# A change to a kernel

A Trainium2 kernel in Tile. Each change is traced through the code before it is run; then its result is given, and at the end why.

## The inputs

From the reference program:

~~~python
kernel_name = 'mk_prb_d2_jaxref_r8_d4d57d'
~~~

The reference program's inputs, by name, type and shape:

~~~text
L0_attn_X: float32 [8, 256, 128]
L0_attn_ln_g: float32 [128]
L0_attn_ln_b: float32 [128]
L0_attn_W_up1: float32 [256, 128]
L0_attn_conv_w: float32 [256, 1, 4]
L0_attn_conv_b: float32 [256]
L0_attn_W_ll: float32 [288, 256]
L0_attn_b_ll: float32 [288]
L0_attn_A_log: float32 [256, 16]
L0_attn_W_up2: float32 [256, 128]
L0_attn_W_down: float32 [128, 256]
L0_attn_b_down: float32 [128]
L0_ffn_Wr: float32 [128, 8]
L0_ffn_W1: float32 [8, 128, 512]
L0_ffn_b1: float32 [8, 512]
L0_ffn_W2: float32 [8, 512, 128]
L0_ffn_b2: float32 [8, 128]
L1_attn_Wq: float32 [8, 16, 16]
L1_attn_Wk: float32 [8, 16, 16]
L1_attn_Wv: float32 [8, 16, 16]
L1_attn_W1: float32 [128, 128]
L1_attn_W2: float32 [128, 128]
L1_attn_gn_w: float32 [128]
L1_attn_gn_b: float32 [128]
L1_ffn_Wr: float32 [128, 16]
L1_ffn_br: float32 [16]
L1_ffn_W1: float32 [16, 128, 512]
L1_ffn_b1: float32 [16, 512]
L1_ffn_W2: float32 [16, 512, 128]
L1_ffn_b2: float32 [16, 128]
~~~

## The kernel

This version passes the check below. Parts that the changes do not touch are left out, as marked.

~~~python
from contextlib import ExitStack
import concourse.bass as bass
import concourse.tile as tile
from concourse import mybir
from concourse.masks import make_identity
from concourse._compat import with_exitstack
F32 = mybir.dt.float32
I32 = mybir.dt.int32
BF16 = mybir.dt.bfloat16
AF = mybir.ActivationFunctionType
ALU = mybir.AluOpType
AX = mybir.AxisListType
PSUM = bass.MemoryType.PSUM
P = 128
NB = 8
L = 256
NT = NB * L
NC = NT // P
DM = 128
D = 256
ND = D // P
N = 16
K = 4
E0 = 8
CAP = 512
NS = CAP // P
LO = 32
HI = CAP // LO
DI = 512
NH = DI // P
E1 = 16
HEADS = 8
HD = DM // HEADS
EPS = 1e-5
BLK = 512
NBLK = NT // BLK
NG = 4
EXP_LN = 6
PADL = L + K - 1
SB = 3
BK = 64
T1 = 2 * NT // P + E1 - 1
ROW1 = DM + 2
WB = DI + NH * DM + NH
EDGES = L // BK - 1
CROW = 32
BCW = CROW + N
FRONT = 11
@with_exitstack
def block_kernel(ctx: ExitStack, tc: tile.TileContext, a: dict, out: bass.AP):
    nc = tc.nc
    def bc(ap, axis, n):
        shape = list(ap.shape)
        shape.insert(axis, n)
        return ap.unsqueeze(axis).to_broadcast(shape)
    const = ctx.enter_context(tc.tile_pool(name="const", bufs=1))
    dram = ctx.enter_context(tc.tile_pool(name="dram", bufs=1, space=bass.MemoryType.DRAM))
    xn_d = dram.tile([NT, DM + E0], F32, name="xn_d")
    acc_d = dram.tile([NT, DM], F32, name="acc_d")
    xs_d = dram.tile([T1 * P, ROW1], F32, name="xs_d")
    C_d = dram.tile([NB, N * L], F32, name="C_d")
    y_d = dram.tile([2 * NT + T1 * P, DM], F32, name="y_d")
    ident = const.tile([P, P], F32, name="ident")
    make_identity(nc, ident)
    ones = const.tile([P, P], F32, name="ones")
    nc.gpsimd.memset(ones, 1.0)
    triu = const.tile([P, P], F32, name="triu")
    nc.gpsimd.affine_select(
        out=triu, in_=ones, compare_op=ALU.is_gt, fill=0.0, base=0,
        pattern=[[1, P]], channel_multiplier=-1,
    )
    eye = const.tile([P, BK], F32, name="eye")
    nc.vector.tensor_reduce(
        eye, ident.rearrange("p (r j) -> p j r", j=BK), AX.X, ALU.add
    )
    step = const.tile([P, BK], F32, name="step")
    nc.vector.tensor_copy(step, eye)
    nc.vector.tensor_sub(step[:, 1:], step[:, 1:], eye[:, 0 : BK - 1])
    less = const.tile([P, BLK // BK], F32, name="less")
    nc.vector.tensor_scalar(less, eye[:, 0 : BLK // BK], -1.0, None, ALU.mult)
    ones_b = const.tile([P, P], BF16, name="ones_b")
    nc.vector.tensor_copy(ones_b, ones)
    triu_b = const.tile([P, P], BF16, name="triu_b")
    nc.vector.tensor_copy(triu_b, triu)
    eps_t = const.tile([P, 1], F32, name="eps_t")
    nc.gpsimd.memset(eps_t, EPS)
    iota_i = const.tile([P, P], I32, name="iota_i")
    nc.gpsimd.iota(iota_i, pattern=[[1, P]], base=0, channel_multiplier=0)
    iota_f = const.tile([P, P], F32, name="iota_f")
    nc.vector.tensor_copy(iota_f, iota_i)
    tok_i = const.tile([P, 2, NC], I32, name="tok_i")
    nc.gpsimd.iota(tok_i[:, 0, :], pattern=[[0, NC]], base=0, channel_multiplier=NC)
    nc.gpsimd.iota(tok_i[:, 1, :], pattern=[[1, NC]], base=0, channel_multiplier=0)
    tok_f = const.tile([P, 2, NC], F32, name="tok_f")
    nc.vector.tensor_copy(tok_f, tok_i)
    runs = const.tile([P, E0, NC], F32, name="runs")
    nc.gpsimd.memset(runs, 1.0)
    nc.gpsimd.memset(runs[:, :, 0:1], 0.0)
    runs1 = const.tile([P, E1, NC], F32, name="runs1")
    nc.gpsimd.memset(runs1, 1.0)
    nc.gpsimd.memset(runs1[:, :, 0:1], 0.0)
    zrow = const.tile([P, DM + 1], F32, name="zrow")
    nc.gpsimd.memset(zrow, 0.0)
    free_i = const.tile([P, T1], I32, name="free_i")
    nc.gpsimd.iota(free_i, pattern=[[P, T1]], base=2 * NT, channel_multiplier=1)
    xs_v = xs_d.rearrange("(t p) d -> p t d", p=P)
    unused = []
    rev_i = const.tile([P, E1], I32, name="rev_i")
    nc.gpsimd.iota(rev_i, pattern=[[-1, E1]], base=E1, channel_multiplier=0)
    rev_f = const.tile([P, E1], F32, name="rev_f")
    nc.vector.tensor_copy(rev_f, rev_i)
    def load(name, shape, src=None, pool=const):
        t = pool.tile(shape, F32, name=name + "_sb")
        tf = t.rearrange("p a b -> p (a b)") if src is not None and len(src.shape) < len(shape) else t
        nc.sync.dma_start(tf, a[name] if src is None else src)
        return t
    mid = ctx.enter_context(tc.tile_pool(name="mid", bufs=1))
    ypr = mid.tile([P, NC, DM], F32, name="ypr")
    def order(i, j):
        tc.add_manual_dep(
            i.ins, j.ins.name,
            mybir.DependencyInfo(mybir.DependencyClass.NoSync, mybir.DependencyReason.DATA),
            reason="order",
        )
    def after_all(i, *groups):
        for g in groups:
            for j in g:
                tc.add_manual_dep(
                    i.ins, j.ins.name,
                    mybir.DependencyInfo(mybir.DependencyClass.Sync, mybir.DependencyReason.DATA),
                    reason="rows by index",
                )
    with ExitStack() as l0:
        ET = mybir.EngineType
        l0.enter_context(tc.manual_schedule(engines={ET.PE, ET.Activation, ET.DVE, ET.Pool}))
        main = l0.enter_context(tc.tile_pool(name="main", bufs=1))
        ps_u = l0.enter_context(tc.tile_pool(name="ps_u", bufs=2, space=PSUM))
        ps_y = l0.enter_context(tc.tile_pool(name="ps_y", bufs=1, space=PSUM))
        ps_m = l0.enter_context(tc.tile_pool(name="ps_m", bufs=2, space=PSUM))
        py = ps_y.tile([P, 2, 2 * L], F32, name="py")
        pyv = py[:, :, 0:L].rearrange("p i (d l) -> p i d l", d=ND)
        tab = py[:, 0, L:]
        def bank(name, shape):
            return ps_m.tile(shape, F32, name=name, tag="m")
        def exp_and_ln():
            nc.scalar.add_instruction(
                mybir.InstLoadActFuncSet(
                    name=nc.get_next_instruction_name(), act_func_set_id=EXP_LN, ins=[], outs=[]
                )
            )
        dg = main.tile([P, ND, N, BK], F32, name="dg")
        sc = main.tile([P, E0, NC], F32, name="sc")
        XnT = main.tile([P, NB, PADL], F32, name="XnT")
        wcv = main.tile([P, K, D], F32, name="wcv")
        An = main.tile([P, ND, N], F32, name="An")
        rA = main.tile([P, ND, N], F32, name="rA")
        def load0(*args):
            return load(*args, pool=main)
        x = main.tile([P, NC, DM], F32, name="x", tag="c8")
        xv = a["x"].rearrange("(c p) d -> p c d", p=P)
        for q in range(4):
            nc.sync.dma_start(x[:, 4 * q : 4 * q + 4, :], xv[:, 4 * q : 4 * q + 4, :])
        alog = load0("alog", [P, ND, N], a["alog"].rearrange("(c p) n -> p c n", p=P))
        wup1 = load0("wup1", [P, D])
        conv_w = main.tile([P, K, D], F32, name="conv_w", tag="Cb", bufs=3)
        nc.sync.dma_start(
            conv_w.rearrange("p k d -> p (k d)"),
            a["conv_w"].rearrange("k d -> (k d)").partition_broadcast(P),
        )
        ln_g = load0("ln_g", [P, 1])
        ln_b = load0("ln_b", [P, 1])
        wr0 = load0("wr0", [P, E0])
        conv_b = load0("conv_b", [P, ND])
        NK = (1 << SB) - 1
        bits = main.tile([P, 30 // SB, NK], I32, name="bits")
        nc.sync.dma_start(
            bits.rearrange("p a b -> p (a b)"),
            a["bits"].rearrange("a b -> (a b)").partition_broadcast(P),
        )
        wup2 = load0("wup2", [P, D])
        wll = load0("wll", [P, ND, D + BCW], a["wll"].rearrange("(c p) e -> p c e", p=P))
        bll_d = load0("bll_d", [P, ND])
        bll_bc = load0("bll_bc", [BCW, 1])
        bdown = load0("bdown", [P, DM], a["bdown"].partition_broadcast(P))
        b1_0 = load0("b1_0", [P, E0, NH])
        wdown = main.tile([P, ND, 2, DM], F32, name="wdown_sb")
        for j in range(2):
            nc.sync.dma_start(
                wdown[j * BK : (j + 1) * BK],
                a["wdown"].rearrange("(c i p) e -> p c i e", p=BK, i=2),
            )
        b2x = load0("b2x", [P, NB, DM])
        st = main.tile([P, NC, 6], F32, name="st")
        mv = main.tile([P, NC, 2], F32, name="mv")
        sd = main.tile([P, NC], F32, name="sd")
        exp_and_ln()
        nc.scalar.activation(An, alog, AF.Exp)
        nc.scalar.activation(sd[:, 0:1], eps_t, AF.Sqrt)
        nc.gpsimd.memset(XnT[:, :, 0 : K - 1], 0.0)
        for c in range(NC):
            if c == 8:
                nc.vector.tensor_scalar(An, An, -1.0, None, ALU.mult)
                nc.vector.reciprocal(rA, An)
            nc.vector.bn_stats(st[:, c, :], x[:, c, :])
            nc.vector.bn_aggr(mv[:, c, :], st[:, c, :])
        nc.scalar.activation(sd, mv[:, :, 1], AF.Sqrt, bias=eps_t)
        for dc in range(ND):
            for n in range(0, N, 8):
                nc.gpsimd.tensor_tensor(
                    dg[:, dc, n : n + 8], bc(eye, 1, 8), bc(rA[:, dc, n : n + 8], 2, BK), ALU.mult
                )
        nc.gpsimd.tensor_tensor(wcv, bc(wup1, 1, K), conv_w, ALU.mult)
        rs = main.tile([P, NC], F32, name="rs")
        nc.vector.reciprocal(rs, sd)
        vi = main.tile([P, NC], F32, name="vi")
        nc.vector.tensor_mul(vi, mv[:, :, 1], rs)
        nc.vector.tensor_mul(vi, vi, rs)
        nc.scalar.activation(vi, vi, AF.Sqrt, bias=eps_t)
        nm = main.tile([P, NC], F32, name="nm")
        nc.vector.scalar_tensor_tensor(nm, mv[:, :, 0], -1.0, rs, ALU.mult, ALU.mult)
        xn = main.tile([P, NC, DM], F32, name="xn", tag="d8")
        xh = main.tile([P, NC, DM], F32, name="xh", tag="a8")
        def normalize(c):
            nc.vector.tensor_scalar(
                xn[:, c, :], x[:, c, :], mv[:, c, 0:1], rs[:, c : c + 1], ALU.subtract, ALU.mult
            )
        normalize(0)
        nc.vector.reciprocal(vi, vi)
        rv = main.tile([P, NC], F32, name="rv")
        nc.vector.tensor_mul(rv, rs, vi)
        nc.vector.tensor_mul(nm, nm, vi)
        xnT = main.tile([P, NT], F32, name="xnT", tag="b8")
        pts = {}
        def transposes(h, lo, src, nm_):
            if lo == 0:
                pts[h, nm_] = ps_u.tile([P, 8, P], F32, name=f"pt_{nm_}{h}", tag="u")
            for j in range(lo, lo + 4):
                nc.tensor.transpose(pts[h, nm_][:, j, :], src[:, 8 * h + j, :], ident)
        for h in range(2):
            for g in range(2):
                q = 2 * h + g
                cols = slice(q * BLK, (q + 1) * BLK)
                for c in range(4 * q, 4 * q + 4):
                    nc.scalar.activation(
                        xh[:, c, :], x[:, c, :], AF.Identity,
                        bias=nm[:, c : c + 1], scale=rv[:, c : c + 1],
                    )
                    if c:
# ... lines 249 to 251 left out
                nc.scalar.activation(
                    XnT[:, 2 * q : 2 * q + 2, K - 1 :],
                    pts[h, "xh"][:, 4 * g : 4 * g + 4, :].rearrange("p (b j) l -> p b (j l)", j=2),
                    AF.Identity, bias=ln_b, scale=ln_g,
                )
                nc.vector.tensor_copy(
                    xnT[:, cols], pts[h, "xn"][:, 4 * g : 4 * g + 4, :].rearrange("p j l -> p (j l)")
                )
        xn_dv = xn_d.rearrange("(p c) d -> p c d", p=P)
        nc.sync.dma_start(xn_dv[:, :, 0:DM], xn)
        xm = {}
        gate, delta, xT, BT, xE = {}, {}, {}, {}, {}
        def front(q):
            cols = slice(q * BLK, (q + 1) * BLK)
            win = slice(2 * q, 2 * q + 2)
            xq = main.tile([P, ND, BLK], F32, name=f"xm{q}", tag="xm", bufs=2)
            gq = main.tile([P, 2, ND, 2, P], F32, name=f"gate{q}", tag="gate", bufs=2)
            xm[q], gate[q] = xq, gq
            for dc in range(ND):
                for h in range(2):
                    pu = bank(f"pu{dc}_{h}_{q}", [P, L])
                    for k in range(K):
                        nc.tensor.matmul(
                            pu, wcv[:, k, dc * P : (dc + 1) * P], XnT[:, 2 * q + h, k : k + L],
                            start=(k == 0), stop=(k == K - 1),
                        )
                    nc.scalar.activation(
                        xq[:, dc, h * L : (h + 1) * L], pu, AF.Silu if q == 0 else AF.Identity,
                        bias=conv_b[:, dc : dc + 1],
                    )
                    yield
            for i in range(2):
                pg = bank(f"pg{i}_{q}", [P, ND, 2, P])
                for dc in range(ND):
                    for j in range(2):
                        nc.tensor.matmul(
                            pg[j * BK : (j + 1) * BK, dc],
                            wup2[:, dc * P + i * BK : dc * P + (i + 1) * BK],
                            XnT[:, win, K - 1 + j * P : K - 1 + (j + 1) * P],
                            start=True, stop=True,
                        )
                if q == 0:
                    nc.scalar.activation(gq[:, i], pg, AF.Silu)
                else:
                    nc.scalar.copy(gq[:, i], pg)
            yield
            if q:
                for f in (
                    xq.rearrange("p d l -> p (d l)"), gq.rearrange("p i d b l -> p (i d b l)")
                ):
                    nc.scalar.activation(f, f, AF.Silu)
            exp_and_ln()
            dq = main.tile([P, ND, BLK], F32, name=f"delta{q}", tag="delta", bufs=2)
            z = main.tile([P, ND, BLK], F32, name=f"z{q}", tag="z")
            w = main.tile([P, ND, BLK], F32, name=f"w{q}", tag="w")
            delta[q] = dq
            for dc in range(ND):
                pd = bank(f"pd{dc}_{q}", [P, BLK])
                for kc in range(ND):
                    nc.tensor.matmul(
                        pd, wll[:, kc, dc * P : (dc + 1) * P], xq[:, kc, :],
                        start=(kc == 0), stop=(kc == ND - 1),
                    )
                nc.scalar.activation(dq[:, dc, :], pd, AF.Relu, bias=bll_d[:, dc : dc + 1])
                nc.scalar.activation(z[:, dc, :], pd, AF.Abs, bias=bll_d[:, dc : dc + 1])
                yield
            nc.scalar.activation(z, z, AF.Exp, scale=-1.0)
            nc.scalar.activation(w, z, AF.Identity, bias=ones[:, 0:1])
            pb = bank(f"pbc{q}", [BCW, BLK])
            for kc in range(ND):
                nc.tensor.matmul(
                    pb, wll[:, kc, D:], xq[:, kc, :], start=(kc == 0), stop=(kc == ND - 1)
                )
            BC = main.tile([BCW, BLK], F32, name=f"BC{q}", tag="BC")
            nc.scalar.activation(BC, pb, AF.Identity, bias=bll_bc)
            CB = main.tile([N, BLK], F32, name=f"CB{q}", tag="CB")
            nc.scalar.copy(CB, BC[CROW:])
            nc.sync.dma_start(
                C_d[2 * q : 2 * q + 2].rearrange("b (n l) -> n b l", l=L),
                BC[CROW:, :].rearrange("n (b l) -> n b l", l=L),
            )
            yield
            nc.vector.tensor_mul(CB, CB, BC[0:N])
            nc.vector.scalar_tensor_tensor(z, w, -1.0, z, ALU.add, ALU.subtract)
            nc.scalar.activation(w, w, AF.Ln)
            BTq = main.tile([P, 8, N + 2], F32, name=f"BT{q}", tag="BT", bufs=2)
            BT[q] = BTq
            pbt = bank(f"pbt{q}", [P, 8, N + 2])
            own = [(slice(0, BK), slice(2, N + 2)), (slice(BK, P), slice(0, N))]
            for rows, at in own:
                for j in range(8):
                    nc.tensor.matmul(
                        pbt[rows, j, at], BC[0:N, j * BK : (j + 1) * BK], ident[0:N, 0:N],
                        start=True, stop=True,
                    )
            for rows, at in own:
                nc.scalar.copy(BTq[rows, :, at], pbt[rows, :, at])
            pe = bank(f"pe{q}", [P, D + N])
            ends = [slice(r * BK, r * BK + BLK // BK) for r in range(2)]
            at = slice(BK - 1, L - BK, BK)
            for kc in range(ND + 1):
                for rows in ends:
                    xw = (xq[:, kc] if kc < ND else BC[0:N])[:, BK - 1 :: BK]
                    nc.tensor.matmul(
                        pe[rows, kc * P : min((kc + 1) * P, D + N)], xw,
                        ident if kc < ND else ident[0:N, 0:N], start=True, stop=True,
                    )
            xe = main.tile([P, D + N], F32, name=f"xe{q}", tag="xe", bufs=2)
            be = main.tile([P, 2, N, EDGES], F32, name=f"be{q}", tag="be", bufs=2)
            for rows in ends:
                nc.scalar.copy(xe[rows], pe[rows])
            for rows in ends:
                nc.gpsimd.tensor_tensor(
                    be[rows],
                    bc(less[rows].rearrange("p (b e) -> p b e", b=2)[:, :, 0:EDGES], 2, N),
                    bc(xe[rows, D:], 1, 2).unsqueeze(3).to_broadcast([BLK // BK, 2, N, EDGES]),
                    ALU.mult,
                )
            xE[q] = xe, be
            for i in range(2):
                px = bank(f"pxT{q}_{i}", [P, 2, D])
                for c in range(2):
                    for kc in range(ND):
                        nc.tensor.transpose(
                            px[:, c, kc * P : (kc + 1) * P],
                            xq[:, kc, (2 * i + c) * P : (2 * i + c + 1) * P], ident,
                        )
                b = 2 * q + i
                xTb = main.tile([P, 2, D], F32, name=f"xT{b}", tag="xT", bufs=3)
                xSb = main.tile([P, 2, D], F32, name=f"xS{b}", tag="xS", bufs=3)
                nc.scalar.copy(xTb, px)
                nc.sync.dma_start(xSb[0:BK], xTb[BK:P])
                nc.sync.dma_start(xSb[BK:P], xTb[0:BK])
                xT[b] = xTb, xSb
                if i == 0:
                    nc.gpsimd.tensor_sub(dq, dq, z)
                    yield
            nc.vector.tensor_add(dq, dq, w)
            complete.add(q)
            yield
            if q == 0:
                pr = bank("prA", [N, D])
                for dc in range(ND):
                    nc.tensor.transpose(pr[:, dc * P : (dc + 1) * P], rA[:, dc, :], ident)
# ... lines 396 to 408 left out
        rAT = main.tile([N, D], F32, name="rAT")
        idx = main.tile([P, E0, NS], I32, name="idx")
        gs = main.tile([P, E0, NS], F32, name="gs")
        GT = main.tile([P, P], F32, name="GT")
# ... lines 413 to 416 left out
        def small(name, dt=F32, **kw):
            return main.tile([P, E0, NC], dt, name=name, **kw)
        def search():
            for i in range(30 // SB):
# ... lines 421 to 423 left out
                ge = main.tile([P, NK, E0, NC], BF16, name=f"ge{i}", tag="ge")
# ... lines 425 to 427 left out
                cp = main.tile([P, NK, E0], BF16, name=f"cp{i}", tag="cp", bufs=2)
# ... lines 429 to 436 left out
                keep = main.tile([P, NK, E0], I32, name=f"keep{i}", tag="keep", bufs=2)
                nc.vector.tensor_scalar(keep, pc, CAP - 0.5, None, ALU.is_ge)
                m = main.tile([P, E0], I32, name=f"m{i}", tag="m", bufs=2)
# ... lines 440 to 444 left out
            def before(v, inc, tag):
                pp = bank(f"pp_{tag}", [P, E0, NC])
                ppf = pp.rearrange("p e c -> p (e c)")
                nc.tensor.matmul(ppf, triu, v.rearrange("p e c -> p (e c)"), start=True, stop=False)
                nc.tensor.matmul(ppf, ones, inc.rearrange("p e c -> p (e c)"), start=False, stop=True)
                return pp
            def runs_before(v, tag):
                inc = small(f"inc_{tag}", tag="inc")
                nc.vector.tensor_tensor_scan(
                    inc.rearrange("p e c -> p (e c)"), runs.rearrange("p e c -> p (e c)"),
                    v.rearrange("p e c -> p (e c)"), 0.0, ALU.mult, ALU.add,
                )
                nc.vector.tensor_sub(inc, inc, v)
                return inc
# ... lines 459 to 463 left out
            cgt = main.tile([P, E0], F32, name="cgt")
# ... lines 465 to 470 left out
            room = main.tile([P, E0], F32, name="room")
# ... lines 472 to 477 left out
            G = main.tile([P, 2, NB, E0], F32, name="G", tag="rr")
# ... lines 479 to 499 left out
        def select(e):
            ol = main.tile([P, NC, LO], BF16, name=f"ol{e}", tag="ol")
# ... lines 502 to 504 left out
            oh = main.tile([P, NC, HI], F32, name=f"oh{e}", tag="oh")
# ... lines 506 to 508 left out
            rr = main.tile([P, NC, 2, HI], BF16, name=f"rr{e}", tag="rr")
# ... lines 510 to 518 left out
            tk = main.tile([P, 2, NS], I32, name=f"tk{e}", tag="tk", bufs=2)
# ... lines 520 to 524 left out
            xg = main.tile([P, NS, DM + E0], F32, name=f"xg{e}", tag="xg", bufs=2)
# ... lines 526 to 536 left out
            if e % 4 == 0:
                XgT[e // 4] = main.tile(
# ... lines 539 to 558 left out
        def experts():
            w12 = {}
            def weights(e):
                w1 = main.tile([P, DI], F32, name=f"w1_{e}", tag="w1", bufs=2)
                nc.sync.dma_start(w1, a["w1_0"][e])
                w2 = main.tile([P, NH, DM], F32, name=f"w2_{e}", tag="w2", bufs=2)
                nc.sync.dma_start(w2, a["w2_0"][e].rearrange("(c p) m -> p c m", p=P))
                w12[e] = w1, w2
            weights(0)
            late = None
            for e in range(E0):
# ... lines 570 to 572 left out
                ht = main.tile([P, NH, CAP], F32, name=f"ht{e}", tag=("c8", "d8")[e % 2])
# ... lines 574 to 592 left out
                for s in range(NS):
# ... lines 594 to 599 left out
                    oc = main.tile([P, DM], F32, name=f"oc{e}_{s}", tag="oc", bufs=4)
# ... lines 601 to 608 left out
        PER = len(units) // NB
        Bd, Cb, pys, U, ab, hh = {}, {}, {}, {}, {}, {}
        def spread_c(b, g):
            t = main.tile([P, NG, L], F32, name=f"Cb{b}_{g}", tag="Cb", bufs=3)
            nc.sync.dma_start(
                t.rearrange("p n l -> p (n l)"),
                C_d[b, g * NG * L : (g + 1) * NG * L].partition_broadcast(P),
            )
            Cb[b, g] = t
        def spread_b(b, g):
            t = main.tile([P, 4, 2, BK], F32, name=f"Bd{b}_{g}", tag="Bd", bufs=3)
            j = 4 * (b % 2)
            engine = nc.gpsimd if 4 * b + g < 6 else nc.vector
            for i in range(2):
                w = slice(2 * i, 2 * i + 2)
                engine.tensor_tensor(
                    t[:, w], step.unsqueeze(1).unsqueeze(1).to_broadcast([P, 2, 2, BK]),
                    bc(BT[b // 2][:, j + 2 * i : j + 2 * i + 2, NG * g + 2 : NG * g + 4], 3, BK),
                    ALU.mult,
                )
            Bd[b, g] = t
        def x_times_b(k):
            b, g, dc = units[k]
            U[k] = ps_u.tile([P, NG, L], F32, name=f"u{k}", tag="u")
            for c in range(2):
                for half in range(2):
                    for r in range(2):
                        rows = slice(r * BK, (r + 1) * BK)
                        t0 = c * P + half * BK
                        nc.tensor.matmul(
                            U[k][:, 2 * r : 2 * r + 2, t0 : t0 + BK],
                            xT[b][r ^ half][rows, c, dc * P : (dc + 1) * P],
                            Bd[b, g][rows, 2 * c + half],
                            start=(c == 0 and half == 0), stop=False,
                        )
            for r in range(2):
                rows = slice(r * BK, r * BK + BLK // BK)
                n = NG * g + 2 * r
                nc.tensor.matmul(
                    U[k][:, 2 * r : 2 * r + 2, BK:L:BK], xE[b // 2][0][rows, dc * P : (dc + 1) * P],
                    xE[b // 2][1][rows, b % 2, n : n + 2, :], start=False, stop=True,
                )
        def decays(k):
            b, g, dc = units[k]
            assert b // 2 in complete
            ab[k] = main.tile([P, NG, L], F32, name=f"ab{k}", tag="ab", bufs=3)
            for n in range(NG):
                nc.scalar.activation(
                    ab[k][:, n, :], delta[b // 2][:, dc, (b % 2) * L : (b % 2 + 1) * L], AF.Exp,
                    scale=An[:, dc, g * NG + n : g * NG + n + 1],
                )
        def steps(k):
            hh[k] = main.tile([P, NG, L], F32, name=f"h{k}", tag="h", bufs=4)
            for n in range(NG):
                i = nc.vector.tensor_tensor_scan(
                    hh[k][:, n, :], U[k][:, n, :], ab[k][:, n, :], 0.0, ALU.add, ALU.mult
                )
            return i
        def times_c(k, w):
            b, g, dc = units[k]
            nc.gpsimd.tensor_mul(hh[k][:, w], hh[k][:, w], Cb[b, g][:, w])
        def sums(k):
            b, g, dc = units[k]
            assert b // 2 in surplus
            for n in range(-1 if g == 0 else 0, NG):
                for i, j in ((0, 0), (1, 1), (0, 1), (1, 0)):
                    rows, cols = slice(i * BK, (i + 1) * BK), slice(j * BK, (j + 1) * BK)
                    if n < 0:
                        w, t0 = eye[rows, :], (b % 2) * L + j * P
                        src = xm[b // 2][rows, dc, t0 : t0 + P]
                    else:
                        w, src = dg[rows, dc, g * NG + n, :], hh[k][rows, n, j * P : (j + 1) * P]
                    nc.tensor.matmul(
                        pyv[cols, i, dc, :], w, src, start=(n < 0 and dc == 0),
                        stop=(k % PER == PER - 1 and n == NG - 1),
                    )
        def gated(b):
            t = gate[b // 2][:, :, :, b % 2, :]
            nc.vector.tensor_mul(t, pyv, t)
        def down(b):
            po = [bank(f"pyo{b}_{j}", [P, DM]) for j in range(2)]
            for d in range(ND):
                for i in range(2):
                    for j in range(2):
                        rows = slice(j * BK, (j + 1) * BK)
                        nc.tensor.matmul(
                            po[j], gate[b // 2][rows, i, d, b % 2, :], wdown[rows, d, i, :],
                            start=(d == 0 and i == 0), stop=False,
                        )
            for j in range(2):
                rows = slice(j * BK, (j + 1) * BK)
                nc.tensor.matmul(po[j], GT[rows, :], b2x[rows, b, :], start=False, stop=True)
            for j in range(2):
                nc.scalar.copy(ypr[:, 2 * b + j, :], po[j])
        pl = bank("pl", [P, NC, E0])
        for c in range(NC):
            nc.tensor.matmul(
                pl[:, c, :], xnT[:, c * P : (c + 1) * P], wr0, start=True, stop=True
            )
        mx = main.tile([P, NC], F32, name="mx")
        nc.vector.tensor_reduce(mx, pl, AX.X, ALU.max)
        ex = main.tile([P, NC, E0], F32, name="ex")
        nc.vector.tensor_tensor(ex, pl, bc(mx, 2, E0), ALU.subtract)
        exp_and_ln()
        nc.scalar.activation(ex, ex, AF.Exp)
        sm = main.tile([P, NC], F32, name="sm")
        nc.vector.tensor_reduce(sm, ex, AX.X, ALU.add)
        nc.vector.reciprocal(sm, sm)
        nc.vector.tensor_mul(ex, ex, bc(sm, 2, E0))
        nc.sync.dma_start(xn_dv[:, :, DM:], ex)
        nc.vector.tensor_copy(sc, ex.rearrange("p c e -> p e c"))
        nc.vector.memset(thr, 0)
        find = search()
        next(find)
        front0 = front(0)
        for i in range(FRONT - 1):
            next(front0)
            if i % 2 and i < 10:
                next(find)
        spread_c(0, 0)
        spread_b(0, 0)
        spread_b(0, 1)
        decays(0)
        x_times_b(0)
        decays(1)
        def base():
            for h in range(4):
                t = x[:, 4 * h : 4 * h + 4, :]
                nc.gpsimd.tensor_add(t, t, xn[:, 4 * h : 4 * h + 4, :])
                yield
                nc.gpsimd.tensor_add(t, t, bc(bdown, 1, 4))
                yield
            acc0.append(nc.sync.dma_start(acc_d.rearrange("(p c) d -> p c d", p=P), x))
        acc0 = []
        running = [front0, find, base()]
        START = {0: front(1), 16: front(2), 32: front(3)}
        SEL0 = None
        parts = 0
        chains, fronts = [], []
        chosen = 0
        PACE = 5
        work = experts()
        for k in range(len(units) + 4):
            if k in START:
                fronts = [START[k]]
                first_unit = k + 16
                running.insert(0, START[k])
            if k < len(units):
                if k >= PER + 2 and (k - 2) % PER == 0:
                    gated((k - 2) // PER - 1)
                b, g, dc = units[k]
                scanned = steps(k)
            downs = PER + 4 <= k < len(units) and (k - 4) % PER == 0
            part = None
            hidden = parts % 5 == 0 and parts // 5 in ready and not downs
            if parts % 5:
                part = next(work, None)
                parts += 1
# ... lines 767 to 777 left out
            if k + 2 < len(units):
                decays(k + 2)
                if dc == 0:
                    spread_c(*units[k + 2][0:2])
            if k + 4 < len(units) and dc == 0:
                spread_b(*units[k + 4][0:2])
            if k < len(units):
                if k >= PER + 4 and (k - 4) % PER == 0:
                    down((k - 4) // PER - 1)
            elif k == len(units) + 1:
                gated(NB - 1)
            elif k == len(units) + 2:
                down(NB - 1)
            for t in list(running):
                if t in chains and part == "hidden":
                    continue
                if t in fronts:
                    late = k + 15 - fronts.count(t) > first_unit
                    if (downs or part == "hidden") and not late:
                        continue
                    fronts.append(t)
                if next(t, 0) == 0:
                    running.remove(t)
                    if t is find:
                        SEL0 = k + 1
            if SEL0 is not None and k >= SEL0 and (k - SEL0) % PACE == 0 and chosen < E0:
                t = select(chosen)
                chains.append(t)
                next(t)
                running.append(t)
                chosen += 1
            if k == 20:
                i = nc.sync.dma_start(xs_v[:, :, 0 : DM + 1], bc(zrow, 1, T1))
                after_all(i, [scanned])
                unused.append(i)
            if k == 40:
                with nc.allow_non_contiguous_dma(reason="one word of each row"):
                    unused.append(
                        nc.sync.dma_start(xs_v[:, :, DM + 1 :], free_i.bitcast(F32).unsqueeze(2))
                    )
        for _ in work:
# ... lines 819 to 824 left out
    main = l1.enter_context(tc.tile_pool(name="main1", bufs=1))
    work = l1.enter_context(tc.tile_pool(name="work1", bufs=2))
    ps_a = l1.enter_context(tc.tile_pool(name="ps_a", bufs=6, space=PSUM))
    ps_r = l1.enter_context(tc.tile_pool(name="ps_r", bufs=2, space=PSUM))
    def bank1(name, shape):
        return ps_a.tile(shape, F32, name=name, tag="a")
    x1 = main.tile([P, NC, DM], F32, name="x1")
    accv = acc_d.rearrange("(p c) d -> p c d", p=P)
    quarter = [slice(4 * q, 4 * q + 4) for q in range(4)]
    for qs in quarter:
        after_all(nc.sync.dma_start(x1[:, qs, :], accv[:, qs, :]), added)
    wr1 = load("wr1", [P, E1])
    br1 = load("br1", [P, E1], a["br1"].partition_broadcast(P))
    wq = [load(f"wq{g}", [P, P]) for g in range(2)]
    wk = [load(f"wk{g}", [P, P]) for g in range(2)]
# ... lines 840 to 847 left out
    vz = [main.tile([P, 4, HEADS, 2 * HD], F32, name=f"vz{i}") for i in range(2)]
    for t in vz:
        nc.gpsimd.memset(t, 0.0)
    xk = main.tile([P, NC, 2, ROW1], F32, name="xk")
    for k in range(2):
        nc.gpsimd.iota(
            xk[:, :, k, DM + 1].bitcast(I32), pattern=[[1, NC]], base=k * NT,
            channel_multiplier=NC,
        )
    xn = xk[:, :, 0, 0:DM]
    st = main.tile([P, NC, 6], F32, name="st1")
    mv = main.tile([P, NC, 2], F32, name="mv1")
    sd = main.tile([P, NC], F32, name="sd1")
    rs = main.tile([P, NC], F32, name="rs1")
    xnT = main.tile([P, NT], F32, name="xn1T")
    pw = bank1("pw", [P, P])
    nc.tensor.matmul(pw, wvT, cen, start=True, stop=True)
    wv = const.tile([P, P], F32, name="wv")
    nc.scalar.copy(wv, pw)
    nc.scalar.activation(sd[:, 0:1], eps_t, AF.Sqrt)
    pl = bank1("pl1", [P, NC, E1])
    def deviation(q):
        qs = quarter[q]
        nc.vector.tensor_add(x1[:, qs, :], x1[:, qs, :], ypr[:, qs, :])
        for c in range(4 * q, 4 * q + 4):
            nc.vector.bn_stats(st[:, c, :], x1[:, c, :])
        for c in range(4 * q, 4 * q + 4):
            nc.vector.bn_aggr(mv[:, c, :], st[:, c, :])
        nc.scalar.activation(sd[:, qs], mv[:, qs, 1], AF.Sqrt, bias=eps_t)
    def normal(q):
        qs = quarter[q]
        nc.vector.reciprocal(rs[:, qs], sd[:, qs])
        pt = bank1(f"pt1_{q}", [P, BLK])
        for c in range(4 * q, 4 * q + 4):
            nc.vector.tensor_scalar(
                xn[:, c, :], x1[:, c, :], mv[:, c, 0:1], rs[:, c : c + 1],
                ALU.subtract, ALU.mult,
            )
        for j in range(4):
            nc.tensor.transpose(pt[:, j * P : (j + 1) * P], xn[:, 4 * q + j, :], ident)
        nc.scalar.copy(xnT[:, q * BLK : (q + 1) * BLK], pt)
    def logits(q):
        for c in range(4 * q, 4 * q + 4):
            nc.tensor.matmul(
                pl[:, c, :], xnT[:, c * P : (c + 1) * P], wr1, start=True, stop=True
            )
    deviation(0)
# ... lines 895 to 902 left out
    decay = main.tile([P, HEADS, 3 * P], F32, name="decay_sb")
    last = nc.vector.tensor_copy(rs[:, 0:1], rs[:, 0:1])
    after_all(nc.sync.dma_start(decay, a["decay"]), [last])
    qk = {}
    def project_qk(q, g):
        for nm, w in (("q", wq[g]), ("k", wk[g])):
            t = main.tile([P, BLK], F32, name=f"{nm}T{g}_{q}", tag=f"{nm}T{g}", bufs=2)
            pq = bank1(f"p{nm}{g}_{q}", [P, BLK])
            nc.tensor.matmul(pq, w, xnT[:, q * BLK : (q + 1) * BLK], start=True, stop=True)
            nc.scalar.copy(t, pq)
            qk[q, nm, g] = t
    def project_v(q):
        pv = bank1(f"pv{q}", [P, 4, DM])
        for j in range(4):
            c = 4 * q + j
            nc.tensor.matmul(pv[:, j, :], xnT[:, c * P : (c + 1) * P], wv, start=True, stop=True)
        for g in range(2):
            nc.scalar.copy(
                vz[q % 2].rearrange("p c (i g) e -> p c i g e", g=2)[:, :, :, g, g * HD : (g + 1) * HD],
                pv.rearrange("p c (i g e) -> p c i g e", g=2, e=HD)[:, :, :, g, :],
            )
    pr = main.tile([P, NC, E1], F32, name="pr")
    nc.vector.tensor_add(pr, pl, bc(br1, 1, NC))
    mx = main.tile([P, NC], F32, name="mx1")
# ... lines 927 to 931 left out
    sm = main.tile([P, NC], F32, name="sm1")
# ... lines 933 to 935 left out
    sg = main.tile([P, NT], F32, name="sg")
# ... lines 937 to 941 left out
    left = main.tile([P, NC, E1], F32, name="left")
    hits = []
    for k in range(2):
# ... lines 945 to 947 left out
        hit = main.tile([P, NC, E1], F32, name=f"hit{k}")
# ... lines 949 to 970 left out
    def decayed(b, g, ps):
        sts = []
        for i in range(4):
            t = work.tile([P, 3 * P], F32, name=f"st{b}_{g}_{i}", tag="st", bufs=8)
            done = nc.vector.tensor_mul(t, ps[i], decay[:, 2 * i + g, :])
            sts.append(t)
        if 4 <= 2 * b + g - 1 + 4 < AHEAD:
            weights(2 * b + g + 3, done)
        return sts
    def values(b, g, sts, pret):
        b0 = (b % 2) * L
        z = vz[(b // 2) % 2]
        for part in range(2):
            for i in range(4):
                cols = slice(part * 2 * P, (part + 2) * P if part == 0 else 3 * P)
                nc.tensor.matmul(
                    pret[32 * i : 32 * i + 32, b0 + part * P : b0 + L],
                    z[:, 2 * (b % 2) + part, 2 * i + g, :], sts[i][:, cols],
                    start=(g == 0 and part == 0), stop=(g == 1 and part == 1),
                )
    def norm(q, pret):
        cols = slice(q * BLK, (q + 1) * BLK)
        sq = work.tile([P, BLK], F32, name=f"sq{q}", tag="sq", bufs=2)
        nc.scalar.activation(sq, pret, AF.Square)
        rt = work.tile([P, BLK], F32, name=f"rt{q}", tag="rt", bufs=2)
# ... lines 996 to 999 left out
        nc.scalar.activation(sq, pvar, AF.Sqrt, bias=eps_t)
# ... lines 1001 to 1016 left out
    mark = main.tile([P, E1, NC], F32, name="mark")
# ... lines 1018 to 1020 left out
    mark_b = main.tile([P, E1, NC], BF16, name="mark_b")
    nc.vector.tensor_copy(mark_b, mark)
    inc = main.tile([P, E1, NC], F32, name="inc1")
# ... lines 1024 to 1027 left out
    last_b = main.tile([P, E1], BF16, name="last_b")
    nc.vector.tensor_copy(last_b, inc[:, :, NC - 1])
    exc_b = main.tile([P, E1, NC], BF16, name="exc_b")
# ... lines 1031 to 1042 left out
    tl_i = main.tile([P, E1], I32, name="tl_i")
    nc.vector.tensor_scalar(tl_i, pn, float(P - 1), None, ALU.add)
    nc.vector.tensor_scalar(tl_i, tl_i, 7, None, ALU.logical_shift_right)
    tl = main.tile([P, E1], F32, name="tl")
    nc.vector.tensor_copy(tl, tl_i)
    end = main.tile([P, E1], F32, name="end")
    nc.vector.tensor_tensor_scan(end, ones[:, 0:E1], tl, 0.0, ALU.mult, ALU.add)
    base = main.tile([P, E1], F32, name="base")
    nc.vector.tensor_sub(base, end, tl)
    place = main.tile([P, E1, NC], F32, name="place")
# ... lines 1053 to 1056 left out
    for k in range(2):
        nc.vector.tensor_mul(hits[k], hits[k], place.rearrange("p e c -> p c e"))
        t = main.tile([P, NC], I32, name=f"pos{k}")
# ... lines 1060 to 1063 left out
    tb = main.tile([P, T1, E1], F32, name="tb")
    nc.vector.tensor_tensor(tb, bc(end, 1, T1), bc(iota_f[:, 0:T1], 2, E1), ALU.is_le)
    bank_f = main.tile([P, T1], F32, name="bank_f")
    nc.vector.tensor_reduce(bank_f, tb, AX.X, ALU.add)
    bank_i = main.tile([P, T1], I32, name="bank_i")
# ... lines 1069 to 1081 left out
    gt1 = main.tile([P, NC, E1], F32, name="gt1")
    nc.vector.tensor_mul(gt1, pr, mark.rearrange("p e c -> p c e"))
    gT = main.tile([E1, NT], F32, name="gT")
    def gate_rows(q):
        pt = bank1(f"pgt{q}", [E1, BLK])
        for j in range(4):
            nc.tensor.transpose(pt[:, j * P : (j + 1) * P], gt1[:, 4 * q + j, :], ident)
        nc.scalar.copy(gT[:, q * BLK : (q + 1) * BLK], pt)
    G = 4
    AHEAD = 12
    xt, ws, xTs, hids = {}, {}, {}, {}
    def rows(g):
        n = min(G, T1 - G * g)
        t = work.tile([P, G, ROW1], F32, name=f"xt{g}", tag="xt", bufs=4)
        after_all(nc.sync.dma_start(t[:, 0:n, :], xs_v[:, G * g : G * g + n, :]), unused, sent)
        xt[g] = t
    def weights(t, after=None):
        w = work.tile([P, WB], F32, name=f"wb{t}", tag="wb", bufs=AHEAD)
        b = nc.sync.value_load(bank_i[0:1, t : t + 1], min_val=0, max_val=E1 - 1)
        i = nc.sync.dma_start(w, a["bank"][bass.ds(b, 1)].rearrange("o p d -> (o p) d"))
        if after is not None:
            after_all(i, [after])
        ws[t] = w
    put = []
    def tile_in(t):
        pt = bank1(f"pxt{t}", [P, P])
        nc.tensor.transpose(pt, xt[t // G][:, t % G, 0:DM], ident)
        xTs[t] = work.tile([P, P], F32, name=f"xT{t}", tag="xT", bufs=3)
        nc.vector.tensor_copy(xTs[t], pt)
    def tile_hidden(t):
# ... lines 1112 to 1117 left out
        hids[t] = work.tile([P, NH, P], F32, name=f"hid{t}", tag="hid", bufs=3)
# ... lines 1119 to 1123 left out
    def tile_out(t):
        w, xr = ws[t], xt[t // G][:, t % G, :]
        py = bank1(f"py1_{t}", [P, DM])
# ... lines 1127 to 1131 left out
        yo = work.tile([P, DM], F32, name=f"yo{t}", tag="yo", bufs=4)
# ... lines 1133 to 1144 left out
    BEFORE = 11
    AT = {11: 3, 12: 10, 13: 18, 14: 26, 15: 34}
    prets = {}
    posts = []
    def advance():
        for p in list(posts):
            if next(p, 0) == 0:
                posts.remove(p)
    def group(i):
        q, j = divmod(i, 4)
        if j == 0:
            prets[q] = ps_r.tile([P, BLK], F32, name=f"pret{q}", tag="r")
# ... lines 1157 to 1168 left out
    waiting = []
    def last_values(i):
        if waiting:
            values(*waiting.pop())
            if i % 4 == 0:
                posts.append(norm(i // 4 - 1, prets[i // 4 - 1]))
                next(posts[-1])
    def tiles(t):
        if t < T1:
            tile_hidden(t)
        if t + 2 < T1:
            tile_in(t + 2)
        if t:
            tile_out(t - 1)
            if t - 1 + AHEAD < T1:
                weights(t - 1 + AHEAD)
            if t % G == 0 and t // G + 3 < -(-T1 // G):
                rows(t // G + 3)
    for i in range(BEFORE):
# ... lines 1188 to 1194 left out
    for t in range(T1 + 1):
        if nxt < 2 * NB and t == AT[nxt]:
            group(nxt)
            nxt += 1
        elif nxt == 2 * NB and t == 38:
            last_values(2 * NB)
        elif nxt == 2 * NB and t > 39:
            advance()
        tiles(t)
# ... lines 1204 to 1207 left out
    for q in range(4):
        y = work.tile([P, WB], F32, name=f"y{q}", tag="wb", bufs=AHEAD)
        y = y[:, 0 : 8 * DM].rearrange("p (k c d) -> p k c d", k=2, c=4)
        for k in range(2):
            after_all(nc.sync.dma_start(y[:, k], yv[:, k, quarter[q], :]), put)
        xq = x1[:, quarter[q], :]
        for k in range(2):
            nc.vector.tensor_add(xq, xq, y[:, k])
        nc.sync.dma_start(ov[:, quarter[q], :], xq)
def _decay():
    import numpy as np
    lin = np.linspace(np.log(1.0 / 512.0), np.log(1.0 / 32.0), HEADS)
    gammas = (1.0 - np.exp(lin)).astype(np.float32).astype(np.float64)
    diff = np.arange(L)[None, :] - np.arange(P)[:, None]
    d = np.where(
        diff[None] >= 0, gammas[:, None, None] ** np.maximum(diff, 0)[None], 0.0
    ).astype(np.float32)
    return np.ascontiguousarray(np.concatenate([d, d[:, :, :P]], axis=2).transpose(1, 0, 2))
def _columns(v, *lead):
    import numpy as np
    v = np.asarray(v)
    v = v.reshape(*v.shape[:-1], -1, P)
    return np.ascontiguousarray(np.moveaxis(v, -1, 0))
def _heads(w, spread):
    import numpy as np
    w = np.asarray(w)
    bd = np.zeros((P, P), w.dtype)
    for h in range(HEADS):
        if spread is None:
            bd[h * HD : (h + 1) * HD, h * HD : (h + 1) * HD] = w[h]
        elif h % 2 == spread:
            c = 32 * (h // 2)
            bd[h * HD : (h + 1) * HD, c : c + HD] = w[h]
    return bd
def _blocks(v):
    import numpy as np
    v = np.asarray(v)
    t = np.zeros((2, NB, E0, NB, DM), v.dtype)
    for b in range(NB):
        t[:, b, :, b, :] = v
    return t.reshape(P, NB, DM)
def _mean():
    import numpy as np
    return np.kron(np.eye(HEADS), np.full((HD, HD), 1.0 / HD)).astype(np.float32)
def _banks(w1, b1, w2):
    import numpy as np
    w1, b1, w2 = np.asarray(w1), np.asarray(b1), np.asarray(w2)
    w2 = w2.reshape(E1, NH, P, DM).transpose(0, 2, 1, 3).reshape(E1, P, NH * DM)
    return np.ascontiguousarray(
        np.concatenate([w1, w2, b1.reshape(E1, NH, P).transpose(0, 2, 1)], axis=2)
    )
def _layout(i):
    import numpy as np
    c = lambda v: np.ascontiguousarray(np.asarray(v))
    t = lambda v: np.ascontiguousarray(np.asarray(v).T)
    wll, bll = np.asarray(i["L0_attn_W_ll"]), np.asarray(i["L0_attn_b_ll"])
    return {
        "x": c(i["L0_attn_X"]).reshape(NT, DM),
        "ln_g": c(i["L0_attn_ln_g"]).reshape(DM, 1),
        "ln_b": c(i["L0_attn_ln_b"]).reshape(DM, 1),
        "wup1": t(i["L0_attn_W_up1"]),
        "wup2": t(i["L0_attn_W_up2"]),
        "conv_w": t(c(i["L0_attn_conv_w"]).reshape(D, K)),
        "bits": np.array(
            [[(k + 1) << (30 - SB * (j + 1)) for k in range((1 << SB) - 1)] for j in range(30 // SB)],
            np.int32,
        ),
        "conv_b": _columns(i["L0_attn_conv_b"]),
        "wll": np.ascontiguousarray(
            np.concatenate([t(wll[: D + N]), np.zeros((D, CROW - N), np.float32), t(wll[D + N :])], 1)
        ),
        "bll_d": _columns(bll[:D]),
        "bll_bc": np.concatenate(
            [bll[D : D + N], np.zeros(CROW - N, np.float32), bll[D + N :]]
        ).reshape(BCW, 1),
        "b2x": _blocks(i["L0_ffn_b2"]),
        "alog": c(i["L0_attn_A_log"]),
# ... lines 1285 to 1298 left out
        "w2a": c(i["L1_attn_W2"]),
        "gn_w": c(i["L1_attn_gn_w"]).reshape(DM, 1),
        "gn_b": c(i["L1_attn_gn_b"]).reshape(DM, 1),
        "decay": _decay(),
        "wr1": c(i["L1_ffn_Wr"]),
        "br1": c(i["L1_ffn_br"]),
        "bank": _banks(i["L1_ffn_W1"], i["L1_ffn_b1"], i["L1_ffn_W2"]),
        "b2_1": c(i["L1_ffn_b2"]),
    }
def kernel(**inputs):
# ... lines 1309 to 1312 left out
    for name, v in _layout(inputs).items():
        arrays[f"in_{name}_dram"] = v
        args[name] = nc.dram_tensor(
            f"in_{name}_dram", v.shape, mybir.dt.from_np(v.dtype), kind="ExternalInput"
        ).ap()
    out = nc.dram_tensor("out_0_dram", (NT, DM), F32, kind="ExternalOutput").ap()
    with tile.TileContext(nc) as tc:
        block_kernel(tc, args, out)
    r = _run(nc, [arrays], core_ids=[0])
    return r.results[0]["out_0_dram"].reshape(NB, L, DM)
~~~

## The check

Each version is built for the chip and then run in the instruction-level simulator with its race detector on. The run must end, and the outputs must be finite and agree with the reference within bounds. A version can fail by a data race, a semaphore race, a deadlock, NaN or inf, wrong values, a read of memory that it has not written, or a refusal by the build. The simulator fills memory that was never written with NaN and refuses most reads of bytes that still belong to an earlier tile. Tile gives a tile its slot at its first write; tiles of one tag take their slots in the order in which the code first writes them, while other ready work may be reordered; a deadlock over slots is found when the kernel is built.

## Change 1, to the kernel above

~~~diff
--- before.py
+++ after.py
@@ -45,7 +45,7 @@
 EDGES = L // BK - 1
 CROW = 32
 BCW = CROW + N
-FRONT = 11
+FRONT = 9
 @with_exitstack
 def block_kernel(ctx: ExitStack, tc: tile.TileContext, a: dict, out: bass.AP):
     nc = tc.nc
@@ -151,7 +151,6 @@
         dg = main.tile([P, ND, N, BK], F32, name="dg")
         sc = main.tile([P, E0, NC], F32, name="sc")
         XnT = main.tile([P, NB, PADL], F32, name="XnT")
-        wcv = main.tile([P, K, D], F32, name="wcv")
         An = main.tile([P, ND, N], F32, name="An")
         rA = main.tile([P, ND, N], F32, name="rA")
         def load0(*args):
@@ -162,11 +161,7 @@
             nc.sync.dma_start(x[:, 4 * q : 4 * q + 4, :], xv[:, 4 * q : 4 * q + 4, :])
         alog = load0("alog", [P, ND, N], a["alog"].rearrange("(c p) n -> p c n", p=P))
         wup1 = load0("wup1", [P, D])
-        conv_w = main.tile([P, K, D], F32, name="conv_w", tag="Cb", bufs=3)
-        nc.sync.dma_start(
-            conv_w.rearrange("p k d -> p (k d)"),
-            a["conv_w"].rearrange("k d -> (k d)").partition_broadcast(P),
-        )
+        conv_w = load0("conv_w", [P, ND, K], a["conv_w"].rearrange("(c p) k -> p c k", p=P))
         ln_g = load0("ln_g", [P, 1])
         ln_b = load0("ln_b", [P, 1])
         wr0 = load0("wr0", [P, E0])
@@ -209,7 +204,6 @@
                 nc.gpsimd.tensor_tensor(
                     dg[:, dc, n : n + 8], bc(eye, 1, 8), bc(rA[:, dc, n : n + 8], 2, BK), ALU.mult
                 )
-        nc.gpsimd.tensor_tensor(wcv, bc(wup1, 1, K), conv_w, ALU.mult)
         rs = main.tile([P, NC], F32, name="rs")
         nc.vector.reciprocal(rs, sd)
         vi = main.tile([P, NC], F32, name="vi")
@@ -268,18 +262,24 @@
             gq = main.tile([P, 2, ND, 2, P], F32, name=f"gate{q}", tag="gate", bufs=2)
             xm[q], gate[q] = xq, gq
             for dc in range(ND):
-                for h in range(2):
-                    pu = bank(f"pu{dc}_{h}_{q}", [P, L])
-                    for k in range(K):
-                        nc.tensor.matmul(
-                            pu, wcv[:, k, dc * P : (dc + 1) * P], XnT[:, 2 * q + h, k : k + L],
-                            start=(k == 0), stop=(k == K - 1),
-                        )
-                    nc.scalar.activation(
-                        xq[:, dc, h * L : (h + 1) * L], pu, AF.Silu if q == 0 else AF.Identity,
-                        bias=conv_b[:, dc : dc + 1],
+                pu = bank(f"pu{dc}_{q}", [P, BLK])
+                nc.tensor.matmul(
+                    pu, wup1[:, dc * P : (dc + 1) * P], XnT[:, win, K - 1 :],
+                    start=True, stop=True,
+                )
+                nc.vector.tensor_scalar(
+                    xq[:, dc, :], pu, conv_w[:, dc, K - 1 :], conv_b[:, dc : dc + 1],
+                    ALU.mult, ALU.add,
+                )
+                to, u = (t.rearrange("p (b l) -> p b l", l=L) for t in (xq[:, dc, :], pu))
+                for j in range(1, K):
+                    nc.vector.scalar_tensor_tensor(
+                        to[:, :, j:], u[:, :, 0 : L - j], conv_w[:, dc, K - 1 - j : K - j],
+                        to[:, :, j:], ALU.mult, ALU.add,
                     )
-                    yield
+                if q == 0:
+                    nc.scalar.activation(xq[:, dc, :], xq[:, dc, :], AF.Silu)
+                yield
             for i in range(2):
                 pg = bank(f"pg{i}_{q}", [P, ND, 2, P])
                 for dc in range(ND):
@@ -723,7 +723,7 @@
         front0 = front(0)
         for i in range(FRONT - 1):
             next(front0)
-            if i % 2 and i < 10:
+            if i in (1, 2, 3, 5, 7):
                 next(find)
         spread_c(0, 0)
         spread_b(0, 0)
@@ -792,7 +792,7 @@
                 if t in chains and part == "hidden":
                     continue
                 if t in fronts:
-                    late = k + 15 - fronts.count(t) > first_unit
+                    late = k + FRONT + 4 - fronts.count(t) > first_unit
                     if (downs or part == "hidden") and not late:
                         continue
                     fronts.append(t)
@@ -1267,7 +1267,7 @@
         "ln_b": c(i["L0_attn_ln_b"]).reshape(DM, 1),
         "wup1": t(i["L0_attn_W_up1"]),
         "wup2": t(i["L0_attn_W_up2"]),
-        "conv_w": t(c(i["L0_attn_conv_w"]).reshape(D, K)),
+        "conv_w": c(i["L0_attn_conv_w"]).reshape(D, K),
         "bits": np.array(
             [[(k + 1) << (30 - SB * (j + 1)) for k in range((1 << SB) - 1)] for j in range(30 // SB)],
             np.int32,
~~~

### Trace

1. The diff in order.
 - `FRONT = 11` becomes 9.
 - `wcv` (4 KiB per partition) goes.
 - `conv_w` leaves tag `Cb` and becomes a `[P, ND, K]` load (32 bytes).
 - The gpsimd product of `wup1` and `conv_w` goes.
 - In `front`, four banks `pu{dc}_{h}_{q}` become two `pu{dc}_{q}` of `[P, BLK]`. Each gets one matmul, then one `tensor_scalar` and three `scalar_tensor_tensor` on Vector into `xq`, with Silu only for q=0. There are now 2 yields in place of 4.
 - The start-up `next(find)` indices become (1, 2, 3, 5, 7).
 - `late` uses `FRONT + 4`, now 13, where it had 15.
 - `_layout` stores `conv_w` as `[D, K]`.

2. Is the load right? `reshape(D, K)` viewed as `"(c p) k -> p c k"` gives `conv_w[p, c, k]` = weight of channel c*128+p, tap k. The shape `[128, 2, 4]` matches, and `load` takes the equal-rank branch. The DMA writes all of it before Vector reads it. SBUF use falls, and tag `Cb` now holds only the `spread_c` tiles.

3. Is the convolution right? The removed form gave out[t] = sum over k of w[k]·u[t+k-3], with `XnT[:, :, 0:3]` zero. The new base is u[t]·w[3] + bias. Then j=1 adds u[t-1]·w[2], j=2 adds u[t-2]·w[1], and j=3 adds u[t-3]·w[0]. `rearrange("p (b l) -> p b l", l=L)` keeps each sequence apart, so column 256 takes nothing from column 255. The up projection has no bias, so the zero pads agree. Values match up to rounding.

4. Are the operands legal? The moving operand `XnT[:, win, K - 1 :]` is 2×256 = 512 columns and `pu` is 512 fp32, exactly one 2 KiB bank with `start=True`. The output is written as 2-D and the moving operand as 3-D with equal counts; nothing printed forbids it. Each Vector instruction has one PSUM tensor input. The Trainium skill's PSUM page allows at most one, and it allows Vector reads at element alignment. `to` is in SBUF, and the pointer scalars are both fp32 `[P, 1]`. In-place `to[:, :, j:]` uses identical input and output positions. Tile tracks the read-after-write chain on Vector and the bank accesses of PE and Vector.

5. Start-up count. Yields of `front` up to completion: 2 conv, 1 gates, 2 delta, 1 BC, 1 at `i == 0`, 1 after `complete.add(q)`, making 8. `range(FRONT - 1)` makes 8 calls, so `complete` holds 0 before `decays(0)`. The removed form had 10 yields up to completion and 10 calls. `find` is advanced five times in both. Its steps fall after the second conv, gates, first delta, BC and completion. The body of `search` is partly left out, but no new run of banks between two of its steps is longer than the one it replaces.

6. Deadline for completion in the main loop. With d = k - start and s skips so far, `fronts.count(t)` is 1 + d - s. `late` is k + 13 - count > start + 16, which is s > 4, so at most 5 skips. The eighth advance falls at worst at d = 7 + 5 = 12. `decays(16)` runs at k=14, so its assert holds. `BT[1]` is made in advance 7, at worst d = 11, before `spread_b` at k=12. This deadline closes.

7. Does the earlier arrival of later stages meet tiles still in use? `PER` is 8: 4 groups times 2 `dc`, 64 units. `front(2)` starts at k=16 and `front(3)` at k=32. With `bufs=2`, `xm` of q=2 takes the slot of q=0. The last reads of xm0 are in `sums` for units 8 and 9 (g == 0) and in front 0 itself. The `sums` call is unprinted, but those units end several trips before 16. `delta` of q=0 is last read by `decays(15)` at k=13. `BT` of q=0 is last read by `spread_b` for unit 14, at k=10. These close.

8. Tag `gate`, `bufs=2`: q=0 and q=1 fill both slots, and q=2 needs the slot of q=0. Who reads gate0 last? `down(b)` reads `gate[b // 2]`, so it is `down(1)`. The call `down((k - 4) // PER - 1)` gives b=1 at k=20. `gated(1)` is at k=18.

9. When is gate2 first written? In the stage holding `nc.scalar.copy(gq[:, i], pg)`. That was advance 5; with two conv yields it is advance 3. Advances of `front(2)` without skips: k=16 first conv, k=17 second conv, k=18 gates. The removed form reached gates at k=20 at the earliest, after `down(1)` in the same trip, and `downs` is true at k=20, so it was normally skipped there. The new form reaches them two trips before.

10. Could skips push the gates past k=20? A skip needs `downs`, false for k=16 to 19, or `part == "hidden"`. The printed start of a hidden part needs `parts % 5 == 0`, and the next four parts are the ordinary ones (`if parts % 5: part = next(work, None); parts += 1`), fitting `for s in range(NS)` with NS=4. So the likely number is at most one skip in four trips, and the gates fall at k=18 or 19. The body of `experts` and the lines after `parts += 1` are partly left out, so this count is strong but not complete. `late` only prevents skips.

11. Follow that order. PE fills `pg0_2` and `pg1_2`, both slots of tag `m`. The ACT copy `pg0_2 -> gq[:, 0]` is the first write of gate2, so it waits for gate0's release, which needs the PE reads in `down(1)`. `down(1)` first writes `pyo1_0` and `pyo1_1` of tag `m`, coming after the pg banks in code order. Those need banks that are freed only when ACT has copied pg0 and pg1. ACT waits for PE, and PE waits for ACT. If gates fall at k=18, a further stage of the front also takes an `m` bank before `down(1)`, which adds to the wait. `manual_schedule` names PE and ACT, so neither order bends.

12. The same holds for q=3: gates at k=34 or 35, while `down(3)`, the last reader of gate1, is at k=36. `front(1)` is safe because its slot is fresh.

13. Weighing: arithmetic, operands, space and completion count close. The gate slot cycle follows from printed trip numbers, apart from the number of hidden parts in k=16 to 19. It would be found while the kernel is built, before any value is compared. The forecast is a deadlock over the `gate` slot and the `m` banks.

Verdict before the run: it deadlocks (chance of passing: 20 in 100).

### Result

The version deadlocked.

~~~text
DeadlockException: Deadlock detected!
Tile w2_2_1900 (needed by I-1901, InstDMACopy from kernel.py::565) is waiting for a slot of tag 'w2' of pool 'main' (bufs=2); all of that tag's slots are held by w2_0_1486, w2_1_1490.
Tile w1_3_2280 (needed by I-2281, InstDMACopy from kernel.py::563) is waiting for a slot of tag 'w1' of pool 'main' (bufs=2); all of that tag's slots are held by w1_1_1488, w1_2_1898.
Tile gate2_1579 (needed by I-1711, InstTensorCopy from kernel.py::296) is waiting for a slot of tag 'gate' of pool 'main' (bufs=2); all of that tag's slots are held by gate0_350, gate1_575.
Tile po0_3_1736 (needed by I-1737, InstMatmult from kernel.py::596) is waiting for a slot of tag 'm' of pool 'ps_m' (bufs=2); all of that tag's slots are held by pg0_2_1706, pg1_2_1712.
Tile Cb3_1_2122 (needed by I-2123, InstDMACopy from kernel.py::613) is waiting for a slot of tag 'Cb' of pool 'main' (bufs=3); all of that tag's slots are held by Cb2_2_1701, Cb2_3_1854, Cb3_0_1986.
If the tiles on a line above must be live at the same time, raise bufs= for their tag or give some of them another tag.
  line 1319, in kernel: with tile.TileContext(nc) as tc:
~~~

## Trying a fix

Step 11 found it: `gate2_1579`, first written by I-1711, waits for `gate0_350`, while `po0_3_1736`, needed by I-1737, waits behind `pg0_2_1706` and `pg1_2_1712` in the two `m` slots. A repair must move the gates stage back behind `down(1)` and `down(3)`.

~~~diff
--- before.py
+++ after.py
@@ -742,5 +742,5 @@
         acc0 = []
         running = [front0, find, base()]
-        START = {0: front(1), 16: front(2), 32: front(3)}
+        START = {2: front(1), 18: front(2), 34: front(3)}
         SEL0 = None
         parts = 0
@@ -752,5 +752,5 @@
             if k in START:
                 fronts = [START[k]]
-                first_unit = k + 16
+                first_unit = k + 14
                 running.insert(0, START[k])
             if k < len(units):
~~~

Gates, advance 3, now fall at k=20 and k=36 at the earliest, after `down(1)` and `down(3)`. `first_unit` stays 16, 32 and 48. `late` becomes s > 2, so at most 3 skips put advance 8 at k=28 and advance 7 at k=27, before `decays(32)` at k=30 and `spread_b` at k=28. Every stage after the convolution regains its old trip; no space is added. The left-out lines and the rounding of the new Vector convolution remain the risk, a small one. Chance of passing: 86 in 100.

The patched version passed the check.

The run confirms that the later starts end the deadlock and that the results agree; the patched version was not run on a chip. The patch cures the fault for the check, keeps the whole change, and gives up two trips of early convolution. "A repair must move the gates stage back" is too strong: a third `gate` slot is untested. "Every stage after the convolution regains its old trip" holds for the earliest trips only; skips may shift them.

## Why change 1 failed

The rule comes from the code and the message: a tag's slot is freed only after its tile's last use, so with `bufs=2` the first write of a third tile waits until one of the first two is freed, here for the last reader of `gate0`. In a manual order, nothing that this reader waits for may in turn wait for that write; here the tensor queue ahead of `down(1)` needed the `m` banks that ACT could not empty. What protected these lines before was the place of the gates as the fifth advance: with a start at k=16 that is k=20 at the earliest, where `down(1)` is issued before the `running` loop.

On a chip. The build stops while the instructions are being ordered, so no program exists and nothing reaches a chip.

The trace in hindsight. The trace's forecast was right. Steps 8, 9 and 11 decided it: last reader at k=20, gates two trips earlier, and a cycle between ACT and PE through tag `m`.

Step 11 has the cycle right but stops at a later bank than the first blocked one: it names `pyo1_0` and `pyo1_1`. The message names `po0_3`, likely an expert's bank, whose matmul is earlier on the tensor queue; `down(1)` is stuck behind it.

Step 10 left k=18 or 19 open because of left-out lines. The ids settle it: those between `Cb2_2_1701` and `pg0_2_1706` leave room only for the DMA of `spread_c` and for `spread_b` in trip 18. There was no skip.

Step 12's second cycle, at k=34 or 35 against `down(3)` at k=36, was not shown by the failing run. The patched version has its gates of q=3 at k=36 or later. The other counts recompute as stated: 8 yields up to completion, 5 calls of `find` in the start-up loop, at most 5 skips.

To carry over. When yields are removed from a generator that is interleaved with other work under a manual schedule, recompute the trip at which each later stage first writes a double-buffered tag. Compare it with the trip of the old tile's last reader, and check which shared PSUM banks the waiting stage holds meanwhile.
